# A change to a kernel

A Trainium2 kernel in raw Bass. Each change is traced through the code before it is run; then its result is given, and at the end why.

## The inputs

From the reference program:

~~~python
kernel_name = 'mk_macaron_d2_jaxref_r8_0a67de'
~~~

The reference program's inputs, by name, type and shape:

~~~text
L0_attn_hidden_states: float32 [16, 256, 256]
L0_attn_Wq: float32 [256, 1024]
L0_attn_Wk: float32 [256, 1024]
L0_attn_Wv: float32 [256, 2048]
L0_attn_Wg: float32 [256, 2048]
L0_attn_Ws: float32 [256, 1024]
L0_attn_Wo: float32 [2048, 256]
L0_attn_g_norm_weight: float32 [128]
L0_ffn_gate_w: float32 [64, 256]
L0_ffn_w_gate: float32 [64, 256, 128]
L0_ffn_w_up: float32 [64, 256, 128]
L0_ffn_w_down: float32 [64, 128, 256]
L1_attn_Wi: float32 [256, 256]
L1_attn_Wf: float32 [256, 256]
L1_attn_Wg: float32 [256, 256]
L1_attn_Wo: float32 [256, 256]
L1_attn_gnorm_w: float32 [256]
L1_ffn_lut: float32 [16]
L1_ffn_gate_idx: int32 [688, 256]
L1_ffn_up_idx: int32 [688, 256]
L1_ffn_down_idx: int32 [256, 688]
~~~

## The kernel

This version passes the check below. Parts that the changes do not touch are left out, as marked.

~~~python
import itertools
from contextlib import ExitStack
import concourse.bass as bass
from concourse import mybir
F32 = mybir.dt.float32
F32R = mybir.dt.float32r
U32 = mybir.dt.uint32
I32 = mybir.dt.int32
ALU = mybir.AluOpType
ACT = mybir.ActivationFunctionType
AX = mybir.AxisListType
P = 128
D = 256
DC = D // P
B, T = 16, 256
# ... lines 16 to 18 left out
H, DK, DV, M = 16, 64, 128, 64
INTER = 688
NLUT = 16
FT = -(-INTER // P)
FLAST = INTER - (FT - 1) * P
WIDE = DC * H * DV
LCOL = INTER * D // (P * B)
PIECE = 2048
# ... lines 27 to 30 left out
UP_AT = 64
GUW = TAIL + UP_AT + FLAST
class Mem:
# ... lines 34 to 38 left out
    def ps(self, name, shape):
        size = 1
        for n in shape[1:]:
            size *= n
        whole = self.ctx.enter_context(self.nc.psum_tensor(self.tag + name, [P, -(-size // 512) * 512], F32))
        part = whole[0:shape[0], 0:size]
        return part.rearrange("p (a b) -> p a b", b=shape[2]) if len(shape) == 3 else part
# ... lines 46 to 54 left out
    engine.nop(nofuse=True)
def flat_rows(matrix):
    return matrix.rearrange("a b -> (a b)").rearrange("(p c) -> p c", p=P)
def constants(nc, mem):
    c = {
        "ident": mem.sb("ident", [P, P]),
        "causal": mem.sb("causal", [P, 3, P]),
        "minus_half": mem.sb("minus_half", [P, 8]),
        "earlier": mem.sb("earlier", [P, P]),
# ... lines 64 to 71 left out
    with nc.Block(no_gpsimd_drain=True) as block:
        @block.gpsimd
        def _(pool):
            nc.gpsimd.memset(c["ident"][:, :], 0.0).then_inc(s_set, 1)
            nc.gpsimd.memset(c["causal"][:, :, :], 1.0).then_inc(s_set, 1)
# ... lines 77 to 105 left out
def moe_router(nc, cst, tag, past, x_src, gate_w, rows, fresh, slot_tok, counts):
# ... lines 107 to 113 left out
    NB = 6
    TRIPLES = (range(0, 3), range(3, 6), range(6, 8), range(8, 11), range(11, 14), range(14, 16))
    with ExitStack() as ctx:
        mem = Mem(nc, ctx, tag)
# ... lines 118 to 121 left out
        row = mem.sb("row", [P, R, 2, 2, ROW])
# ... lines 123 to 148 left out
        bank = [mem.ps(f"bank{k}", [P, 512]) for k in range(NB)]
# ... lines 150 to 174 left out
        def of_bank(table, k):
            ps, first, n, e4 = picked_bank(k)
# ... lines 177 to 199 left out
        with nc.Block(no_gpsimd_drain=True) as block:
# ... lines 201 to 251 left out
            def _(act):
# ... lines 253 to 287 left out
                for k in filter(by_sign, range(4 * len(TRIPLES))):
                    ps, first, n, e4 = picked_bank(k)
# ... lines 290 to 292 left out
                    nc.scalar.activation(of_bank(tbase[:, :], k), ps[:, :, P], ACT.Copy)
                    for r in range(n):
                        e = 4 * (first + r) + e4
                        sign = nc.scalar.activation(signs[:, rank(k) % 2, r, :], ps[:, r, 0:P], ACT.Sign, bias=cst["slot_half"][:, 0:1], scale=-1.0,
# ... lines 297 to 299 left out
            def _(pool):
# ... lines 301 to 303 left out
                nc.gpsimd.tensor_copy(local[:, :, P], cst["tile_base"][:, 0:1].to_broadcast([P, NG])).then_inc(base_set, 1)
                def scales(j):
# ... lines 306 to 311 left out
                    nc.gpsimd.tensor_scalar(mean[:, k, :], mv[:, k, :, 0], -1.0, None, ALU.mult).then_inc(shifted, 1)
                    pool.wait_ge(shifted, 2 * j + 2)
                    nc.gpsimd.tensor_tensor(out=rstd[:, k, :], in0=ve[:, k, :], in1=cst["minus_half"][:, 0:4],
                                            op=ALU.pow).then_inc(rstd_ok, 1)
                    pool.wait_ge(rstd_ok, j + 1)
                    nc.gpsimd.tensor_tensor(out=shift[:, k, :], in0=mean[:, k, :], in1=rstd[:, k, :],
                                            op=ALU.mult).then_inc(shift_ok, 1)
                def weigh(j):
                    pool.wait_ge(rden_ok, j + 1)
                    nc.gpsimd.tensor_tensor(out=row[:, j % R, :, :, :].rearrange("p u h c -> p (u h) c")[:, :, D:ROW], in0=ex[:, j % 2, :, :],
                                            in1=rden[:, j % 2, :].unsqueeze(2).to_broadcast([P, 4, E]), op=ALU.mult).then_inc(weights, 1)
# ... lines 323 to 329 left out
            def _(dve):
# ... lines 331 to 364 left out
                for j in range(NJ):
# ... lines 366 to 374 left out
                    for u in range(2):
                        dve.wait_ge(maskT[u], j + 1)
                        at = slice((2 * j + u) * P, (2 * j + u + 1) * P)
                        nc.vector.tensor_tensor_scan(cum[:, at], cst["causal"][:, 1, :], psM[u][:, :], 0.0,
                                                     ALU.mult, ALU.add).then_inc(keyed[u], 1)
# ... lines 380 to 385 left out
                for half in range(2):
                    own = slice(half * (NG // 2), (half + 1) * (NG // 2))
                    nc.vector.tensor_tensor(out=reached[:, own, :], in0=cst["slot_row"][:, :].unsqueeze(1).to_broadcast([P, NG // 2, CAP]),
# ... lines 389 to 391 left out
                    for g in range(own.start, own.stop):
                        nc.vector.scalar_tensor_tensor(out=holds[:, g, :], in0=cst["slot_row"][:, :], scalar=passed[:, g:g + 1],
                                                       in1=reached[:, g, :], op0=ALU.is_lt, op1=ALU.mult).then_inc(holds_ok, 1)
                for k in itertools.filterfalse(by_sign, range(4 * len(TRIPLES))):
                    ps, first, n, e4 = picked_bank(k)
# ... lines 397 to 399 left out
                    nc.vector.tensor_copy(of_bank(tbase[:, :], k), ps[:, :, P])
                    for r in range(n):
                        e = 4 * (first + r) + e4
                        under_slot = nc.vector.scalar_tensor_tensor(out=under[:, rank(k) % 2, r, :], in0=ps[:, r, 0:P], scalar=cst["slot_col"][:, 0:1],
                                                                    in1=cst["causal"][:, 1, :], op0=ALU.is_le, op1=ALU.mult,
# ... lines 405 to 410 left out
                for signed in (by_four[:, 0:split, 1], by_four[:, :, 3]):
                    nc.vector.tensor_scalar(signed, signed, 0.5, float(P // 2), ALU.mult, ALU.add).then_inc(halved, 1)
                nc.vector.tensor_scalar(fill[:, :], tbase[:, :], 0.0, cst["slot_pad"][:, 0:1], ALU.is_equal, ALU.mult).then_inc(filled, 1)
# ... lines 414 to 421 left out
            def _(pe):
                def turn(j):
                    for u in range(2):
# ... lines 425 to 427 left out
                        for h in range(2):
                            for c in range(DC):
                                nc.tensor.transpose(psT[u][:, c, h * P:(h + 1) * P], row[:, j % R, u, h, c * P:(c + 1) * P],
                                                    cst["ident"][:, :]).then_inc(turned[u], 1)
                def score(j):
                    for u in range(2):
# ... lines 434 to 436 left out
                        for h in range(2):
                            for c in range(DC):
                                mm = nc.tensor.matmul(psL[u][:, h, :], lnT[:, u, c, h * P:(h + 1) * P], gwT[:, c, :],
                                                      start=(c == 0), stop=(c == DC - 1))
                            mm.then_inc(logits[u], 1)
                pe.wait_ge(gw_here, 16)
                for c in range(DC):
                    nc.tensor.transpose(psG[:, c, :], gw_in[:, c * P:(c + 1) * P], cst["ident"][0:E, 0:E]).then_inc(gw_turned, 1)
# ... lines 445 to 448 left out
                for j in range(NJ):
                    if j + 1 < NJ:
                        score(j + 1)
                    for u in range(2):
# ... lines 453 to 455 left out
                        nc.tensor.transpose(psM[u][:, :], chosen[:, u, :, :].rearrange("p h e -> p (h e)"),
                                            cst["ident"][:, :]).then_inc(maskT[u], 1)
# ... lines 458 to 460 left out
                nc.tensor.matmul(psG[:, 0, 0:NG], cst["earlier"][:, :], local[:, :, P - 1], start=True, stop=True).then_inc(lo_ps, 1)
                for u in range(2):
                    pe.wait_ge(keyed[u], NJ)
                for k in range(4 * len(TRIPLES)):
                    ps, first, n, e4 = picked_bank(k)
# ... lines 466 to 470 left out
                    for r in range(n):
                        mm = nc.tensor.matmul(ps[:, r, :], holds[own, first + r, :], local[own, first + r, 0:P + 1], start=True, stop=True)
                    mm.then_inc(picked[by_sign(k)], 1)
        past.held.close()
    return mem
def moe_experts(nc, cst, tag, past, rows, w_gate, w_up, w_down, slot_tok, stream_a, stream_b, pool_dma, run, wide=None, scales_here=None, turns=None):
    U = 8
    V = 8
    W = 4
    AHEAD = 6
    with ExitStack() as ctx:
        mem = Mem(nc, ctx, tag)
# ... lines 483 to 490 left out
        psX = [mem.ps(f"psX{u}", [P, DC, CAP]) for u in range(2)]
        psH = [mem.ps(f"psH{u}", [P, 2, CAP]) for u in range(2)]
        psY = [mem.ps(f"psY{u}", [P, D]) for u in range(2)]
# ... lines 494 to 507 left out
        if groups:
            psW = [mem.ps(f"psW{u}", [P, 4 * P]) for u in range(2)]
# ... lines 510 to 519 left out
        def half_of(h):
            src, high, low, scale = pieces[h // 2]
            at = slice((h % 2) * (PIECE // 2), (h % 2 + 1) * (PIECE // 2))
            return stage[:, (h // 2) % 2, at], high[:, at], low[:, at], scale
        wgv = w_gate.rearrange("e (c p) f -> e p c f", p=P)
        wuv = w_up.rearrange("e (c p) f -> e p c f", p=P)
        with nc.Block(no_gpsimd_drain=True) as block:
# ... lines 527 to 561 left out
            def _(pe):
                def rows_turned(e):
# ... lines 564 to 567 left out
                    for c in range(DC):
                        nc.tensor.transpose(psX[u][:, c, :], xg[:, e % U, c * P:(c + 1) * P], cst["ident"][:, :]).then_inc(turned[u], 1)
                def hidden(e):
# ... lines 571 to 575 left out
                    for g, w in enumerate((wg, wu)):
                        for c in range(DC):
                            mm = nc.tensor.matmul(psH[u][:, g, :], w[:, e % V, c, :], xgT[:, u, c, :],
                                                  start=(c == 0), stop=(c == DC - 1))
                        mm.then_inc(hid[u], 1)
# ... lines 581 to 586 left out
                def turn_group(k):
                    high, low, srcs, ps = group_of(k)
# ... lines 589 to 591 left out
                    at = 0
                    for src in srcs:
                        rows, cols = src.shape
                        mm = nc.tensor.transpose(psW[k % 2][0:cols, at:at + rows], src, cst["ident"][0:rows, 0:rows])
                        at += rows
                    mm.then_inc(raw_turned, 1)
# ... lines 598 to 608 left out
            def _(act):
# ... lines 610 to 626 left out
                def group_high(k):
                    high, low, srcs, ps = group_of(k)
                    if low is not None:
                        act.wait_ge(raw_turned, k + 1)
                        nc.scalar.activation(high, ps, ACT.Copy).then_inc(high_ok, 1)
# ... lines 632 to 649 left out
            def _(dve):
                def low_part(h):
# ... lines 652 to 655 left out
                    else:
                        dve.wait_ge(scales_here, 16 * 2)
                        nc.vector.scalar_tensor_tensor(out=low, in0=raw, scalar=scale, in1=high, op0=ALU.mult,
                                                       op1=ALU.subtract).then_inc(piece_low, 1)
                def weighted(e):
# ... lines 661 to 664 left out
                    nc.vector.tensor_scalar(y[:, e % W, :], psY[u][:, :], xg[:, k, D + e:D + e + 1], 0.5, ALU.mult, ALU.mult).then_inc(y_ok[u], 1)
                def group_low(k):
                    high, low, srcs, ps = group_of(k)
                    if low is None:
                        dve.wait_ge(raw_turned, k + 1)
                        nc.vector.tensor_copy(high, ps).then_inc(left_ps, 1)
                    else:
                        dve.wait_ge(high_ok, 1 + sum(groups[i][1] is not None for i in range(k)))
                        nc.vector.tensor_tensor(out=low, in0=ps, in1=high, op=ALU.subtract).then_inc(left_ps, 1)
                for e in range(E):
# ... lines 675 to 678 left out
                    nc.vector.tensor_tensor(out=hT[:, u, :], in0=psH[u][:, 1, :], in1=sil[:, u, :],
                                            op=ALU.mult).then_inc(gated[u], 1)
# ... lines 681 to 698 left out
def attention(nc, cst, w, tag, past, stream_a, stream_b, x_out, second, zero_row, indices, looked_up):
    HQ = 4
    QPB = H // HQ
    TT = T // P
    NH = HQ // 2
    N = QPB * B
    with ExitStack() as ctx:
        mem = Mem(nc, ctx, tag)
# ... lines 707 to 713 left out
        lnT = mem.sb("lnT", [P, 2, DC, T], F32R)
        qT = mem.sb("qT", [P, NH, T])
        kT = mem.sb("kT", [P, NH, T])
        em = mem.sb("em", [P, TT, HQ * M])
        emT = mem.sb("emT", [P, NH, T])
        v = mem.sb("v", [P, 2, TT, HQ * DV])
        tg = mem.sb("tg", [P, TT, HQ * DV])
        rz = mem.sb("rz", [P, NH, T])
        at = mem.sb("at", [P, HQ, 3 * P])
        bt = at
        sq = mem.sb("sq", [P, TT * HQ * DV])
        okn = sq[:, 0:NH * T].rearrange("p (a t) -> p a t", a=NH)
        ez = sq[:, NH * T:2 * NH * T].rearrange("p (s m) -> p s m", m=M)
        mxs = mem.sb("mxs", [P, TT * HQ])
        sm = mem.sb("sm", [P, TT * HQ])
        es = mem.sb("es", [P, TT * HQ])
        pzT = mem.sb("pzT", [P, NH, T])
        ss = mem.sb("ss", [P, TT * HQ])
        ms = mem.sb("ms", [P, TT * HQ])
        orstd = mem.sb("orstd", [P, TT, HQ])
        o1 = mem.sb("o1", [P, TT, HQ * DV])
        o2 = o1
        oT = mem.sb("oT", [P, 2, HQ, T], F32R)
        index = mem.sb("index", [P, 3, LCOL], I32)
# ... lines 738 to 745 stand in the diff
                 "v_ps v_ok q_ps q_ok k_ps k_ok g_ps th_ok tg_ok s_ps sc_ok em_ok scan_ok rz_ok et_ps et_ok "
                 "at_ps at_ok ok_ps okn_ok okb_ps mx_ok sub_ok pe_ok sm_ok es_ok ezt_ps pzt_ok bt_ps bt_ok "
                 "ov_ps sq_ok ss_ok ms_ok orstd_ok o1_ok o2_ok ot_ps oth_ok otl_ok out_ps acc_ok "
                 "index_here picked looked looked_out zeroed")
        (x_here, x_out_done, xs_ok, xacc_ok, stats, moments, shifted, rstd_ok, ln_ok, ln_ps, lnTh_ok, lnTl_ok,
         v_ps, v_ok, q_ps, q_ok, k_ps, k_ok, g_ps, th_ok, tg_ok, s_ps, sc_ok, em_ok, scan_ok, rz_ok, et_ps, et_ok,
         at_ps, at_ok, ok_ps, okn_ok, okb_ps, mx_ok, sub_ok, pe_ok, sm_ok, es_ok, ezt_ps, pzt_ok, bt_ps, bt_ok,
         ov_ps, sq_ok, ss_ok, ms_ok, orstd_ok, o1_ok, o2_ok, ot_ps, oth_ok, otl_ok, out_ps, acc_ok,
         index_here, picked, looked, looked_out, zeroed) = (mem.sem(n) for n in names.split())
        av = stream_a[0:NTOK, :].rearrange("(b t p) d -> b p t d", t=TT, p=P)
        bv = stream_b[0:NTOK, :].rearrange("(b t p) d -> b p t d", t=TT, p=P)
        ov = x_out[0:NTOK, :].rearrange("(b t p) d -> b p t d", t=TT, p=P)
        def over_slots(stat):
            return stat[:, :].unsqueeze(2).to_broadcast([P, TT * HQ, M])
        def flat(a):
            return a.rearrange("p a b -> p (a b)")
        with nc.Block(no_gpsimd_drain=True) as block:
            @block.sync
            def _(sp):
# ... lines 765 to 782 left out
                for b in range(B):
                    if b + 1 < B:
                        load(b + 1)
                    for t in range(TT):
                        at = (TT * b + t) * P
                        sp.dma_start(second[at:at + P, :], zero_row).then_inc(zeroed, 16)
# ... lines 789 to 798 left out
            def _(pool):
# ... lines 800 to 802 left out
                def rstd_of_stream(b):
# ... lines 804 to 806 left out
                    nc.gpsimd.tensor_tensor(out=rstd[:, :], in0=ve[:, :], in1=cst["minus_half"][:, 0:TT], op=ALU.pow).then_inc(rstd_ok, 1)
# ... lines 808 to 812 left out
                def look_up(b, codes):
                    for c in codes:
                        if c == 0:
# ... lines 816 to 819 left out
                            nc.gpsimd.tensor_scalar(found[:, :, :], index[:, :, :], 0.0, w["lut"][:, 0:1],
                                                    ALU.is_equal, ALU.mult).then_inc(looked, 1)
                        else:
                            pool.wait_ge(looked, NLUT * b + c)
                            nc.gpsimd.tensor_scalar(pick[:, :, :], index[:, :, :], float(c), w["lut"][:, c:c + 1],
                                                    ALU.is_equal, ALU.mult).then_inc(picked, 1)
# ... lines 826 to 832 left out
                for n in range(N):
# ... lines 834 to 842 left out
                    nc.gpsimd.tensor_tensor(out=flat(orstd[:, :, :]), in0=ms[:, :], in1=cst["minus_half"][:, 0:TT * HQ], op=ALU.pow).then_inc(orstd_ok, 1)
                    pool.wait_ge(orstd_ok, n + 1)
                    pool.wait_ge(o1_ok, TT * n + TT)
                    for a in range(NH):
                        part = o1[:, :, :].rearrange("p t (h v) -> p t h v", v=DV)[:, :, 2 * a:2 * a + 2, :]
                        nc.gpsimd.tensor_tensor(out=part, in0=part, in1=orstd[:, :, 2 * a:2 * a + 2].unsqueeze(3).to_broadcast([P, TT, 2, DV]),
                                                op=ALU.mult).then_inc(o2_ok, 1)
            @block.scalar
            def _(act):
                def copy(out, in_, done, scale=1.0):
                    nc.scalar.activation(out, in_, ACT.Copy, scale=scale).then_inc(done, 1)
                def high_of_stream(b):
# ... lines 855 to 857 left out
                    copy(lnT[:, 0, :, :].rearrange("p c t -> p (c t)"), psC[0], lnTh_ok)
# ... lines 859 to 861 left out
                def query(m):
                    act.wait_ge(q_ps, m + 1)
                    copy(flat(qT[:, :, :]), psA[1 - m % 2], q_ok, scale=DK ** -0.5)
                def key(m):
                    act.wait_ge(k_ps, m + 1)
                    copy(flat(kT[:, :, :]), psA[m % 2], k_ok)
# ... lines 868 to 870 left out
                def turned_exps(m):
                    act.wait_ge(scan_ok, NH * m + NH)
                    if m > 0:
                        act.wait_ge(bt_ps, HQ * m)
                    copy(flat(emT[:, :, :]), psC[1], et_ok)
                def gate_tanh(m, t):
                    if m > 0:
                        act.wait_ge(o1_ok, TT * m)
# ... lines 879 to 893 left out
                for n in range(N):
                    ahead = n + 1 < N
                    if ahead:
# ... lines 897 to 901 left out
                    if ahead:
# ... lines 903 to 905 left out
                    if ahead:
# ... lines 907 to 910 left out
                    for t in range(TT):
                        if t == 0:
                            act.wait_ge(ov_ps, n + 1)
                        else:
                            act.wait_ge(o1_ok, TT * n + 1)
                        nc.scalar.activation(sq[:, t * HQ * DV:(t + 1) * HQ * DV], psD[:, t, :], ACT.Square).then_inc(sq_ok, 1)
                    if ahead:
# ... lines 918 to 921 left out
            def _(dve):
# ... lines 923 to 929 left out
                def normalise_stream(b):
                    dve.wait_ge(rstd_ok, b + 1)
                    for t in range(TT):
                        nc.vector.tensor_scalar(ln[:, t, :], xs[:, t, :], mv[:, t, 0:1], rstd[:, t:t + 1],
                                                ALU.subtract, ALU.mult).then_inc(ln_ok, 1)
                def low_of_stream(b):
                    dve.wait_ge(lnTh_ok, b + 1)
                    nc.vector.tensor_tensor(out=lnT[:, 1, :, :].rearrange("p c t -> p (c t)"), in0=psC[0],
# ... lines 938 to 941 left out
                        nc.vector.tensor_tensor(out=oT[:, 1, 2 * a:2 * a + 2, :].rearrange("p a t -> p (a t)"), in0=psD[:, a, :],
                                                in1=oT[:, 0, 2 * a:2 * a + 2, :].rearrange("p a t -> p (a t)"),
                                                op=ALU.subtract).then_inc(otl_ok, 1)
                def add_output(n):
                    dve.wait_ge(out_ps, n + 1)
                    dve.wait_ge(xacc_ok, n // QPB + 1)
                    if n > 0:
                        dve.wait_ge(acc_ok, n)
                    nc.vector.tensor_tensor(out=xacc[:, :, :].rearrange("p t d -> p (t d)"), in0=psC[0],
                                            in1=xacc[:, :, :].rearrange("p t d -> p (t d)"), op=ALU.add).then_inc(acc_ok, 1)
# ... lines 952 to 963 stand in the diff
                                                   op0=ALU.add, op1=ALU.mult).then_inc(tg_ok, 1)
                def gated_output(n, t):
                    nc.vector.tensor_tensor(out=o1[:, t, :], in0=psD[:, t, :], in1=tg[:, t, :], op=ALU.mult).then_inc(o1_ok, 1)
                def running_sum(m, a):
                    dve.wait_ge(et_ps, m + 1)
                    part = psC[1][:, a * T:(a + 1) * T]
                    nc.vector.tensor_tensor_scan(rz[:, a, :], cst["causal"][:, 1, 0:1].to_broadcast([P, T]), part, 0.0, ALU.mult, ALU.add).then_inc(scan_ok, 1)
                def invert(m, a):
                    dve.wait_ge(scan_ok, NH * m + a + 1)
                    nc.vector.reciprocal(rz[:, a, :], rz[:, a, :]).then_inc(rz_ok, 1)
                def squares(n):
                    dve.wait_ge(sq_ok, TT * n + TT)
                    nc.vector.reduce_sum(ss[:, :], sq.rearrange("p (s v) -> p s v", v=DV), axis=AX.X).then_inc(ss_ok, 1)
                    dve.wait_ge(ss_ok, n + 1)
                    dve.wait_ge(es_ok, n + 1)
                    nc.vector.scalar_tensor_tensor(out=ms[:, :], in0=ss[:, :], scalar=4.0 / DV, in1=es[:, :],
                                                   op0=ALU.mult, op1=ALU.add).then_inc(ms_ok, 1)
                moments_of_stream(0)
                normalise_stream(0)
                low_of_stream(0)
                clip(0)
                for a in range(NH):
# ... lines 986 to 995 stand in the diff
                    dve.wait_ge(ok_ps, n + 1)
                    dve.wait_ge(rz_ok, NH * n + NH)
                    nc.vector.tensor_tensor(out=flat(okn), in0=psC[0], in1=flat(rz[:, :, :]), op=ALU.mult).then_inc(okn_ok, 1)
                    if ahead:
                        clip(n + 1)
                    dve.wait_ge(okb_ps, n + 1)
                    nc.vector.reduce_max(mxs[:, :], psC[1].rearrange("p (s m) -> p s m", m=M), axis=AX.X).then_inc(mx_ok, 1)
                    dve.wait_ge(mx_ok, n + 1)
                    nc.vector.tensor_tensor(out=ez, in0=psC[1].rearrange("p (s m) -> p s m", m=M), in1=over_slots(mxs),
                                            op=ALU.subtract).then_inc(sub_ok, 1)
                    dve.wait_ge(pe_ok, n + 1)
                    nc.vector.reduce_sum(sm[:, :], ez, axis=AX.X).then_inc(sm_ok, 1)
                    dve.wait_ge(sm_ok, n + 1)
                    nc.vector.scalar_tensor_tensor(out=es[:, :], in0=sm[:, :], scalar=4.0 * EPS, in1=sm[:, :],
                                                   op0=ALU.mult, op1=ALU.mult).then_inc(es_ok, 1)
                    if q == 2 and b + 1 < B:
                        normalise_stream(b + 1)
                    if q == 1 and b + 1 < B:
                        moments_of_stream(b + 1)
                    dve.wait_ge(ezt_ps, n + 1)
# ... lines 1016 to 1022 stand in the diff
                        running_sum(n + 1, 1)
                        invert(n + 1, 0)
                        if (n + 1) % QPB == QPB - 1 and n + 2 < N:
                            low_of_stream((n + 1) // QPB + 1)
                        invert(n + 1, 1)
                    dve.wait_ge(ov_ps, n + 1)
                    dve.wait_ge(tg_ok, TT * n + TT)
                    gated_output(n, 1)
# ... lines 1031 to 1043 stand in the diff
            @block.tensor
            def _(pe):
                ident = cst["ident"][:, :]
                def turn_stream(b):
                    pe.wait_ge(ln_ok, TT * b + TT)
                    if b > 0:
                        pe.wait_ge(pzt_ok, QPB * b - 1)
                    for t in range(TT):
                        for c in range(DC):
                            mm = nc.tensor.transpose(psC[0][:, c * T + t * P:c * T + (t + 1) * P], ln[:, t, c * P:(c + 1) * P], ident)
                    mm.then_inc(ln_ps, 1)
                def project(name, dst, m, t, width, ready):
                    at_col = m % QPB * width
                    for c in range(DC):
                        mm = split_matmul(nc, dst, [lnT[:, part, c, t * P:(t + 1) * P] for part in range(2)],
                                          [w[name][part][:, c, at_col:at_col + width] for part in range(2)],
                                          c == 0, c == DC - 1)
                    if ready is not None:
                        mm.then_inc(ready, 1)
                def project_turned(name, dst, m, ready):
                    for a in range(NH):
                        col = (m % QPB * NH + a) * 2 * DK
                        for c in range(DC):
                            mm = split_matmul(nc, dst[:, a * T:(a + 1) * T], [w[name][part][:, c, col:col + 2 * DK] for part in range(2)],
                                              [lnT[:, part, c, :] for part in range(2)], c == 0, c == DC - 1)
                    mm.then_inc(ready, 1)
                def value(m, t):
# ... lines 1071 to 1076 left out
                    project("v", psA[m % 2], m, t, HQ * DV, v_ps)
                def slots(m):
                    if m > 0:
                        pe.wait_ge(tg_ok, TT * m)
                    bank = psA[1 - m % 2]
                    project("s", bank[:, 0:HQ * M], m, 0, HQ * M, None)
                    project("s", bank[:, HQ * M:2 * HQ * M], m, 1, HQ * M, s_ps)
# ... lines 1084 to 1088 left out
                    project_turned("k", psA[m % 2], m, k_ps)
                def gate(m, t):
                    if t == 0:
                        pe.wait_ge(q_ok, m + 1)
                    else:
                        pe.wait_ge(k_ok, m + 1)
                    project("g", psA[(1 - m % 2) if t == 0 else m % 2], m, t, HQ * DV, g_ps)
                def turn_exps(m):
                    pe.wait_ge(em_ok, m + 1)
                    for t in range(TT):
# ... lines 1099 to 1129 stand in the diff
                    for a in range(NH):
                        pe.wait_ge(at_ok, HQ * n + 2 * a + 2)
                        for i, (t, j) in enumerate(((0, 0), (1, 0), (1, 1))):
                            for h in (2 * a, 2 * a + 1):
                                r = (h % 2) * M
                                mm = nc.tensor.matmul(psC[0][r:r + M, a * T + t * P:a * T + (t + 1) * P], em[:, j, h * M:(h + 1) * M],
                                                      at[:, h, i * P:(i + 1) * P], start=(j == 0), stop=(j == t))
                    mm.then_inc(ok_ps, 1)
                def turn_back(n):
                    pe.wait_ge(okn_ok, n + 1)
                    pe.wait_ge(et_ok, n + 1)
                    for t in range(TT):
                        for a in range(NH):
                            mm = nc.tensor.transpose(psC[1][:, t * HQ * M + a * P:t * HQ * M + (a + 1) * P], okn[:, a, t * P:(t + 1) * P], ident)
                    mm.then_inc(okb_ps, 1)
                def turn_weights(n):
                    pe.wait_ge(pe_ok, n + 1)
                    for t in range(TT):
                        for a in range(NH):
                            mm = nc.tensor.transpose(psC[0][:, a * T + t * P:a * T + (t + 1) * P],
                                                     ez[:, t * HQ + 2 * a:t * HQ + 2 * a + 2, :].rearrange("p h m -> p (h m)"), ident)
                    mm.then_inc(ezt_ps, 1)
                def over_j(n):
# ... lines 1153 to 1155 left out
                    pe.wait_ge(bt_ok, HQ * n + HQ)
                    for h in range(HQ):
                        for i, (t, j) in enumerate(((0, 0), (1, 0), (1, 1))):
                            mm = nc.tensor.matmul(psD[:, t, h * DV:(h + 1) * DV], bt[:, h, i * P:(i + 1) * P],
                                                  v[:, n % 2, j, h * DV:(h + 1) * DV], start=(j == 0), stop=(j == t))
                    mm.then_inc(ov_ps, 1)
                def turn_output(n):
                    for a in range(NH):
                        pe.wait_ge(o2_ok, NH * n + a + 1)
                        for h in (2 * a, 2 * a + 1):
                            for t in range(TT):
                                mm = nc.tensor.transpose(psD[:, a, (h % 2) * T + t * P:(h % 2) * T + (t + 1) * P],
                                                         o2[:, t, h * DV:(h + 1) * DV], ident)
                        mm.then_inc(ot_ps, 1)
                def output(n):
                    pe.wait_ge(otl_ok, NH * n + NH)
                    for t in range(TT):
                        for h in range(HQ):
                            mm = split_matmul(nc, psC[0][:, t * D:(t + 1) * D], [oT[:, part, h, t * P:(t + 1) * P] for part in range(2)],
                                              [w["o"][part][:, n % QPB * HQ + h, :] for part in range(2)], h == 0, h == HQ - 1)
                    mm.then_inc(out_ps, 1)
                turn_stream(0)
                value(0, 0)
                slots(0)
                value(0, 1)
                query(0)
# ... lines 1182 to 1190 stand in the diff
                        value(n + 1, 0)
                    slots_read(n)
                    if ahead:
                        slots(n + 1)
                    turn_back(n)
                    if ahead:
                        value(n + 1, 1)
                        query(n + 1)
                    turn_weights(n)
                    if ahead:
                        turn_exps(n + 1)
                    if n > 0:
                        turn_output(n - 1)
                    if ahead:
                        key(n + 1)
                    scores_b(n)
                    if ahead:
                        gate(n + 1, 0)
                        if (n + 1) % QPB == QPB - 1 and n + 2 < N:
                            turn_stream((n + 1) // QPB + 1)
# ... lines 1211 to 1222 stand in the diff
        past.held.close()
    return mem
def gate_up_groups(w_gu, wguT):
    groups = []
    for c in range(DC):
        cols = slice(c * P, (c + 1) * P)
        whole = [w_gu[k][:, f, cols] for k in range(2) for f in range(FT - 1)]
        tails = [w_gu[0][0:FLAST, FT - 1, cols], w_gu[1][0:UP_AT - FLAST, FT - 1, cols], w_gu[1][0:FLAST, FT - 1, cols]]
        for first in range(0, len(whole), 4):
            srcs = whole[first:first + 4]
            at, end = first * P, (first + len(srcs)) * P
            if end == TAIL:
                srcs, end = srcs + tails, GUW
            groups.append((wguT[:, 0, c, at:end], wguT[:, 1, c, at:end], srcs, 0))
# ... lines 1237 to 1257 left out
def split_matmul(nc, out, lhs, rhs, first, last):
    nc.tensor.matmul(out, lhs[0], rhs[0], start=first, stop=False)
    nc.tensor.matmul(out, lhs[0], rhs[1], start=False, stop=False)
    return nc.tensor.matmul(out, lhs[1], rhs[0], start=False, stop=last)
def closing(nc, cst, tag, past, sources, x_out, wguT, wdT, whT, woT, norm_w):
# ... lines 1263 to 1265 left out
    SEQ = W // T
    with ExitStack() as ctx:
        mem = Mem(nc, ctx, tag)
# ... lines 1269 to 1288 left out
        pair = [[mem.ps(f"pair{k}{r}", [P, W]) for r in range(2)] for k in range(2)]
        psT = [mem.ps(f"psT{c}", [P, W]) for c in range(DC)]
        psY = [mem.ps(f"psY{k}", [P, 2 * D]) for k in range(2)]
# ... lines 1292 to 1317 left out
        with nc.Block() as block:
# ... lines 1319 to 1348 left out
            def _(pool):
# ... lines 1350 to 1352 left out
                def norm(stage, m):
# ... lines 1354 to 1358 left out
                    nc.gpsimd.tensor_tensor(out=rstd[:, stage, :], in0=ve[:, stage, :], in1=cst["minus_half"][:, 0:G],
                                            op=ALU.pow).then_inc(rstd_ok[stage], 1)
                def gates(m):
                    pool.wait_ge(tf_ok, DC * m + DC)
                    pool.wait_ge(o_ok, DC * SEQ * m)
                    nc.gpsimd.tensor_scalar(gate[:, :, :], tf[:, :, :], 0.5, 0.5, ALU.mult, ALU.add).then_inc(gate_ok, 1)
                    nc.gpsimd.tensor_scalar(rest[:, :, :], tf[:, :, :], -0.25, 0.25, ALU.mult, ALU.add).then_inc(rest_ok, 1)
                def values(m):
                    pool.wait_ge(rest_ok, m + 1)
                    pool.wait_ge(ai_ok, DC * m + DC)
                    nc.gpsimd.tensor_tensor(out=rest[:, :, :], in0=ai[:, :, :], in1=rest[:, :, :], op=ALU.mult).then_inc(val_ok, 1)
# ... lines 1370 to 1372 left out
                def norm_of_scan(m):
# ... lines 1374 to 1376 left out
                    nc.gpsimd.tensor_tensor(out=orstd[:, :], in0=ms[:, :], in1=cst["minus_half"][:, 0:G], op=ALU.pow).then_inc(orstd_ok, 1)
# ... lines 1378 to 1380 left out
                nc.gpsimd.tensor_scalar(nwh[:, :], nw[:, :], 0.5, None, ALU.mult).then_inc(nw_ok, 1)
# ... lines 1382 to 1396 left out
            def _(act):
# ... lines 1398 to 1401 left out
                def silu(stage, m, f):
                    act.wait_ge(gate_ps[stage], FT * m + f + 1)
                    bank = pair[ffn_pair(stage, f)][0]
                    nc.scalar.activation(sil[rows_of(f), stage // 2, f % 2, :], bank[0:rows_of(f).stop - rows_of(f).start, :],
# ... lines 1406 to 1410 left out
                def tanhs(m):
# ... lines 1412 to 1414 left out
                    for k, dst, ready, done in ((0, tf, f_ps, tf_ok), (1, ti, i_ps, ti_ok), (0, tg, g_ps, tg_ok)):
                        for c in range(DC):
                            act.wait_ge(ready, DC * m + c + 1)
                            nc.scalar.activation(dst[:, c, :], pair[k][c], ACT.Tanh, scale=0.5).then_inc(done, 1)
# ... lines 1419 to 1424 left out
                nc.scalar.activation(hT[32:UP_AT, 0, FT - 1, :].rearrange("p (g t) -> p g t", t=P),
                                     cst["ident"][32:UP_AT, :].unsqueeze(1).to_broadcast([UP_AT - 32, G, P]), ACT.Copy,
# ... lines 1427 to 1459 left out
            def _(dve):
# ... lines 1461 to 1466 left out
                def moments_of(stage, m):
                    if stage == IN:
                        dve.wait_ge(first_ok if m == 0 else added, 2 if m == 0 else m)
                    elif stage == MID:
# ... lines 1471 to 1478 left out
                def normalise(stage, m):
# ... lines 1480 to 1482 left out
                    for g in range(G):
                        nc.vector.tensor_scalar(ln[:, stage, g, :], x_of[stage][:, m % 2, g, :], mv[:, stage, g, 0:1],
                                                rstd[:, stage, g:g + 1], ALU.subtract, ALU.mult).then_inc(ln_ok[stage], 1)
# ... lines 1486 to 1490 left out
                def gated(stage, m, f):
# ... lines 1492 to 1497 left out
                    bank = pair[ffn_pair(stage, f)][1 if f < FT - 1 else 0]
                    nc.vector.tensor_tensor(out=hs[to, stage // 2, f % 2, :], in0=bank[n, :], in1=sil[n, stage // 2, f % 2, :],
                                            op=ALU.mult).then_inc(h_ok[stage], 1)
# ... lines 1501 to 1506 left out
                def result(stage, m, k):
# ... lines 1508 to 1517 left out
                    nc.vector.scalar_tensor_tensor(out=out.rearrange("p g d -> p (g d)"), in0=psY[k], scalar=0.5,
                                                   in1=x_of[stage][:, m % 2, 2 * k:2 * k + 2, :].rearrange("p g d -> p (g d)"),
                                                   op0=ALU.mult, op1=ALU.add).then_inc(res_ok[stage], 1)
                def gate_inputs(m):
                    for k, t, a, ready, free, done in ((1, ti, ai, ti_ok, val_ok, ai_ok), (0, tg, ag, tg_ok, pT_ok, ag_ok)):
                        if m > 0:
                            dve.wait_ge(free, m if k == 1 else DC * m)
                        for c in range(DC):
                            dve.wait_ge(ready, DC * m + c + 1)
                            nc.vector.scalar_tensor_tensor(out=a[:, c, :], in0=t[:, c, :], scalar=1.0, in1=pair[k][c],
                                                           op0=ALU.add, op1=ALU.mult).then_inc(done, 1)
                def scans(m):
# ... lines 1530 to 1534 left out
                    for c in range(DC):
                        for b in range(SEQ):
                            at = slice(b * T, (b + 1) * T)
                            nc.vector.tensor_tensor_scan(o[:, c, at], gate[:, c, at], rest[:, c, at], 0.0, ALU.mult, ALU.add).then_inc(o_ok, 1)
                def weighted(m):
# ... lines 1540 to 1543 left out
                    for c in range(DC):
                        nc.vector.scalar_tensor_tensor(out=pT[:, c, :], in0=ag[:, c, :], scalar=nwh[:, c:c + 1], in1=o[:, c, :],
                                                       op0=ALU.mult, op1=ALU.mult).then_inc(pT_ok, 1)
                def mean_square(m):
                    dve.wait_ge(ss_ps, m + 1)
                    nc.vector.tensor_scalar(ms[:, :], psT[0][:, 0:G], 1.0 / D, EPS, ALU.mult, ALU.add).then_inc(ms_ok, 1)
                def mixed(m, k):
# ... lines 1551 to 1553 left out
                    for g in (2 * k, 2 * k + 1):
                        dve.wait_ge(out_ps, 2 * m + g // 2 + 1)
                        nc.vector.scalar_tensor_tensor(out=x3[:, m % 2, g, :], in0=psY[g // 2][:, (g % 2) * D:(g % 2 + 1) * D],
                                                       scalar=orstd[:, g:g + 1], in1=x2[:, m % 2, g, :],
                                                       op0=ALU.mult, op1=ALU.add).then_inc(res_ok[MID], 1)
# ... lines 1559 to 1563 left out
                for i in range(U + 3):
                    first, mid, last, done = unit(i, 0), unit(i, 1), unit(i, 2), unit(i, 3)
                    for f in range(FT):
# ... lines 1567 to 1570 left out
                        if f == 0 and done is not None:
                            result(OUT, done, 0)
                            result(OUT, done, 1)
# ... lines 1574 to 1613 left out
            def _(pe):
# ... lines 1615 to 1621 left out
                def turn(stage, m, sums):
# ... lines 1623 to 1625 left out
                    for c in range(DC):
                        for g in range(G):
                            mm = nc.tensor.transpose(psT[c][:, g * P:(g + 1) * P], ln[:, stage, g, c * P:(c + 1) * P], cst["ident"][:, :])
                    mm.then_inc(ln_ps[stage], 1)
                def product(dst, weights, stage, ready):
                    for c in range(DC):
                        mm = split_matmul(nc, dst, [weights(part, c) for part in range(2)],
                                          [lnT[:, stage, part, c, :] for part in range(2)], c == 0, c == DC - 1)
                    mm.then_inc(ready, 1)
                def gate_up(stage, m, f):
                    banks = pair[ffn_pair(stage, f)]
                    if f == 0:
                        pe.wait_ge(lnT_lo[stage], DC * m + DC)
                    if f < FT - 1:
                        product(banks[0], lambda part, c: wguT[:, part, c, f * P:(f + 1) * P], stage, gate_ps[stage])
                        product(banks[1], lambda part, c: wguT[:, part, c, UPS + f * P:UPS + (f + 1) * P], stage, up_ps[stage])
                    else:
                        product(banks[0][0:GUW - TAIL, :], lambda part, c: wguT[:, part, c, TAIL:GUW], stage, gate_ps[stage])
                def down(stage, m, k):
                    pe.wait_ge(h_lo[stage], FT * m + FT - 1)
                    for g in (2 * k, 2 * k + 1):
# ... lines 1647 to 1653 left out
                        for part in range(2):
                            mm = nc.tensor.matmul(dst, hT[0:UP_AT + FLAST, 0, FT - 1, g * P:(g + 1) * P],
                                                  wdT[0:UP_AT + FLAST, part, FT - 1, :], start=False, stop=(part == 1))
                    mm.then_inc(down_ps[stage], 1)
                def project(m, which, k, ready):
                    for fc in range(DC):
                        product(pair[k][fc], lambda part, c: whT[:, part, which, c, fc * P:(fc + 1) * P], MID, ready)
                def sums(m):
                    pe.wait_ge(osum_ok, m + 1)
                    psT_free(m)
                    for g in range(G):
                        mm = nc.tensor.matmul(psT[0][:, g:g + 1], osq[:, 0, g * P:(g + 1) * P], cst["causal"][:, 1, 0:1],
                                              start=True, stop=True)
                    mm.then_inc(ss_ps, 1)
                def mix(m):
                    pe.wait_ge(pT_ok, DC * m + DC)
                    for k in range(2):
                        for g in (2 * k, 2 * k + 1):
                            for c in range(DC):
                                mm = nc.tensor.matmul(psY[k][:, (g % 2) * D:(g % 2 + 1) * D], pT[:, c, g * P:(g + 1) * P], woT[:, c, :],
                                                      start=(c == 0), stop=(c == DC - 1))
                        mm.then_inc(out_ps, 1)
                turn(IN, 0, 0)
                for i in range(U + 2):
# ... lines 1678 to 1681 left out
                    for f in range(FT):
                        if first is not None:
                            if f >= 2:
                                pe.wait_ge(h_ok[IN], FT * first + f - 1)
                            elif first > 0:
# ... lines 1687 to 1732 left out
def macaron(nc, x, Wq, Wk, Wv, Wg, Ws, Wo, g_norm, gate_w, w_gate, w_up, w_down,
            Wi1, Wf1, Wg1, Wo1, gnorm1, lut, gate_idx, up_idx, down_idx, out):
    rows = nc.dram_tensor("rows", [NTOK + P, ROW], F32, kind="Internal").ap()
# ... lines 1736 to 1740 left out
    looked_up = [nc.dram_tensor(f"looked_up{k}", idx.shape, F32, kind="Internal").ap()
                 for k, idx in enumerate((gate_idx, up_idx, down_idx))]
    with ExitStack() as ctx:
        mem = Mem(nc, ctx)
        slot_tok = mem.sb("slot_tok", [P, E], U32)
        pool_dma = [mem.sem(f"got{k}") for k in range(8)], mem.sem2("added")
        cst = constants(nc, mem)
        with ExitStack() as inner:
            wmem = Mem(nc, inner)
            w = attention_weights(nc, wmem, g_norm, lut)
            past = moe_router(nc, cst, "r1_", Mem(nc, ctx), x, gate_w, rows, (stream_a, stream_b), slot_tok, counts)
# ... lines 1752 to 1754 left out
            for name, src in (("q", Wq), ("k", Wk), ("s", Ws), ("v", Wv), ("g", Wg), ("o", Wo)):
# ... lines 1756 to 1758 left out
                for r in range(cut):
                    at = slice(r * PIECE, (r + 1) * PIECE)
                    pieces.append((src[:, r * rows_each:(r + 1) * rows_each, :], wide[name][0][:, at], wide[name][1][:, at],
# ... lines 1762 to 1814 left out
~~~

## The check

Each version is built for the chip and then run in the instruction-level simulator with its race detector on. The run must end, and the outputs must be finite and agree with the reference within bounds. A version can fail by a data race, a semaphore race, a deadlock, NaN or inf, wrong values, a read of memory that it has not written, or a refusal by the build. The simulator fills memory that was never written with NaN and refuses most reads of bytes that still belong to an earlier tile.

## Change 1, to the kernel above

~~~diff
--- before.py
+++ after.py
@@ -738,8 +738,9 @@
         pick = mem.sb("pick", [P, 3, LCOL])
         found = mem.sb("found", [P, 3, LCOL])
         psA = [mem.ps(f"psA{k}", [P, 512]) for k in range(2)]
-        psB = [mem.ps(f"psB{k}", [P, 512]) for k in range(2)]
-        psC = [mem.ps(f"psC{k}", [P, 512]) for k in range(2)]
+        psBC = mem.ps("psB", [P, 3, 512])
+        psB = [psBC[:, k, :] for k in range(2)]
+        psC = [mem.ps("psC0", [P, 512]), psBC[:, 2, :]]
         psD = mem.ps("psD", [P, 2, 512])
         psO = [psD[:, k, :] for k in range(2)]
         names = ("x_here x_out_done xs_ok xacc_ok stats moments shifted rstd_ok ln_ok ln_ps lnTh_ok lnTl_ok "
@@ -952,12 +953,20 @@
                 def clip(m):
                     dve.wait_ge(s_ps, m + 1)
                     nc.vector.tensor_scalar(flat(em[:, :, :]), psA[1 - m % 2], -32.0, 32.0, ALU.max, ALU.min).then_inc(sc_ok, 1)
-                def masked(n, heads, ps_ready, done, late=psB):
-                    for h in heads:
-                        dve.wait_ge(ps_ready, HQ * n + h + 1)
-                        bank = psB[h] if h < 2 else late[h - 2]
+                def masked_first(m, h):
+                    dve.wait_ge(at_ps, HQ * m + HQ)
+                    if h < 3:
+                        scores = psBC[:, h, 0:3 * P].rearrange("p (a i) -> p a i", i=P)
+                    else:
+                        scores = psBC[:, :, 3 * P:4 * P]
+                    nc.vector.tensor_tensor(out=at[:, h, :].rearrange("p (a i) -> p a i", i=P), in0=scores, in1=cst["causal"][:, :, :],
+                                            op=ALU.mult).then_inc(at_ok, 1)
+                def masked_second(n):
+                    for h in range(HQ):
+                        dve.wait_ge(bt_ps, HQ * n + h + 1)
+                        bank = psB[h] if h < 2 else psO[h - 2]
                         nc.vector.tensor_tensor(out=at[:, h, :], in0=bank[:, 0:3 * P],
-                                                in1=cst["causal"][:, :, :].rearrange("p a i -> p (a i)"), op=ALU.mult).then_inc(done, 1)
+                                                in1=cst["causal"][:, :, :].rearrange("p a i -> p (a i)"), op=ALU.mult).then_inc(bt_ok, 1)
                 def gate(m, t):
                     dve.wait_ge(th_ok, TT * m + t + 1)
                     nc.vector.scalar_tensor_tensor(out=tg[:, t, :], in0=tg[:, t, :], scalar=1.0, in1=psA[(1 - m % 2) if t == 0 else m % 2],
@@ -986,10 +995,10 @@
                     running_sum(0, a)
                 for a in range(NH):
                     invert(0, a)
-                masked(0, (0, 1), at_ps, at_ok)
                 gate(0, 0)
                 gate(0, 1)
-                masked(0, (2, 3), at_ps, at_ok)
+                for h in range(HQ):
+                    masked_first(0, h)
                 for n in range(N):
                     b, q = divmod(n, QPB)
                     ahead = n + 1 < N
@@ -1016,7 +1025,7 @@
                     nc.vector.tensor_tensor(out=flat(pzT[:, :, :]), in0=psC[0], in1=flat(rz[:, :, :]), op=ALU.mult).then_inc(pzt_ok, 1)
                     if n > 0:
                         low_of_output(n - 1)
-                    masked(n, range(HQ), bt_ps, bt_ok, psO)
+                    masked_second(n)
                     if ahead:
                         dve.wait_ge(pzt_ok, n + 1)
                         running_sum(n + 1, 0)
@@ -1031,13 +1040,14 @@
                     dve.wait_ge(sq_ok, TT * n + 1)
                     gated_output(n, 0)
                     if ahead:
-                        masked(n + 1, (0, 1), at_ps, at_ok)
+                        masked_first(n + 1, 0)
+                        masked_first(n + 1, 1)
                         gate(n + 1, 0)
+                        masked_first(n + 1, 2)
+                        masked_first(n + 1, 3)
                         gate(n + 1, 1)
                     if n > 0:
                         add_output(n - 1)
-                    if ahead:
-                        masked(n + 1, (2, 3), at_ps, at_ok)
                     squares(n)
                 low_of_output(N - 1)
                 add_output(N - 1)
@@ -1099,31 +1109,34 @@
                         for a in range(NH):
                             mm = nc.tensor.transpose(psC[1][:, a * T + t * P:a * T + (t + 1) * P], em[:, t, a * P:(a + 1) * P], ident)
                     mm.then_inc(et_ps, 1)
-                def causal_scores(lhs, rhs, h, ready, late=psB):
-                    a, r = h // 2, (h % 2) * DK
-                    bank = psB[h] if h < 2 else late[h - 2]
-                    nc.tensor.matmul(bank[:, 0:2 * P], lhs[r:r + DK, a, 0:P], rhs[r:r + DK, a, 0:T], start=True, stop=True)
-                    nc.tensor.matmul(bank[:, 2 * P:3 * P], lhs[r:r + DK, a, P:T], rhs[r:r + DK, a, P:T],
-                                     start=True, stop=True).then_inc(ready, 1)
-                def scores_a(m, heads):
-                    for h in heads:
-                        if h < 2:
-                            if m > 0:
-                                pe.wait_ge(bt_ok, HQ * m - 1 + h)
-                            pe.wait_ge(k_ok, m + 1)
-                            pe.wait_ge(q_ok, m + 1)
+                def scores_a(m):
+                    pe.wait_ge(k_ok, m + 1)
+                    pe.wait_ge(q_ok, m + 1)
+                    pe.wait_ge(et_ok, m + 1)
+                    if m > 0:
+                        pe.wait_ge(bt_ok, HQ * (m - 1) + 2)
+                    for h in range(HQ):
+                        a, r = h // 2, (h % 2) * DK
+                        if h < 3:
+                            nc.tensor.matmul(psBC[:, h, 0:2 * P], kT[r:r + DK, a, 0:P], qT[r:r + DK, a, 0:T], start=True, stop=True)
+                            mm = nc.tensor.matmul(psBC[:, h, 2 * P:3 * P], kT[r:r + DK, a, P:T], qT[r:r + DK, a, P:T], start=True, stop=True)
                         else:
-                            pe.wait_ge(at_ok, HQ * m + h - 1)
-                        causal_scores(kT, qT, h, at_ps)
+                            for i, (t, j) in enumerate(((0, 0), (1, 0), (1, 1))):
+                                mm = nc.tensor.matmul(psBC[:, i, 3 * P:4 * P], kT[r:r + DK, a, j * P:(j + 1) * P],
+                                                      qT[r:r + DK, a, t * P:(t + 1) * P], start=True, stop=True)
+                        mm.then_inc(at_ps, 1)
                 def scores_b(n):
                     pe.wait_ge(pzt_ok, n + 1)
                     pe.wait_ge(et_ok, n + 1)
+                    pe.wait_ge(at_ok, HQ * n + HQ)
                     for h in range(HQ):
-                        if h < 2:
-                            pe.wait_ge(at_ok, HQ * n + h + 3)
-                        elif n > 0:
+                        if h == 2 and n > 0:
                             pe.wait_ge(otl_ok, NH * n)
-                        causal_scores(emT, pzT, h, bt_ps, psO)
+                        a, r = h // 2, (h % 2) * DK
+                        bank = psB[h] if h < 2 else psO[h - 2]
+                        nc.tensor.matmul(bank[:, 0:2 * P], emT[r:r + DK, a, 0:P], pzT[r:r + DK, a, 0:T], start=True, stop=True)
+                        nc.tensor.matmul(bank[:, 2 * P:3 * P], emT[r:r + DK, a, P:T], pzT[r:r + DK, a, P:T],
+                                         start=True, stop=True).then_inc(bt_ps, 1)
                 def slots_read(n):
                     if n > 1:
                         pe.wait_ge(acc_ok, n - 1)
@@ -1182,9 +1195,8 @@
                 key(0)
                 turn_exps(0)
                 gate(0, 0)
-                scores_a(0, (0, 1))
                 gate(0, 1)
-                scores_a(0, (2, 3))
+                scores_a(0)
                 for n in range(N):
                     ahead = n + 1 < N
                     if ahead:
@@ -1211,12 +1223,10 @@
                         gate(n + 1, 1)
                     over_j(n)
                     if ahead:
-                        scores_a(n + 1, (0, 1))
+                        scores_a(n + 1)
                     if n > 0:
                         pe.wait_ge(lnTl_ok, min((n + 1) // QPB + (2 if (n + 1) % QPB == QPB - 1 else 1), B))
                         output(n - 1)
-                    if ahead:
-                        scores_a(n + 1, (2, 3))
                 turn_output(N - 1)
                 pe.wait_ge(acc_ok, N - 1)
                 output(N - 1)
~~~

### Trace

1. The diff, hunk by hunk.
 - PSUM: `psBC` is one tensor of three banks. `psB[0..1]` are its banks 0 and 1, `psC[1]` is its bank 2, and `psC[0]` is a separate bank.
 - DVE: `masked` becomes `masked_first` (heads 0 to 2 in columns 0:384 of banks 0 to 2, head 3 in columns 384:512 of all three) and `masked_second` (`psB`, then `psO`).
 - DVE prologue: four `masked_first` calls after both gates.
 - DVE loop: `masked_second(n)`, then `masked_first(n + 1, ...)` interleaved with the gates and ahead of `add_output(n - 1)`.
 - PE: `causal_scores` goes. `scores_a(m)` does four heads behind `k_ok`, `q_ok`, `et_ok`, `bt_ok`. `scores_b` waits for `at_ok` once and for `otl_ok` at head 2.
 - PE prologue and loop: a single `scores_a`, placed before `output(n - 1)`.

2. Allocation. `ps` gives `[P, 1536]` and the rearrange with `b=shape[2]` = 512 gives [P, 3, 512]. Banks: `psA` 2, `psBC` 3, `psC0` 1, `psD` 2, which is 8. Before it was 2+2+2+2 = 8. Each slice `psBC[:, k, :]` is 2 KiB, one bank. Uses such as `psC[1].rearrange("p (s m) -> p s m", m=M)` and `psC[1][:, a * T:...]` work on a [P, 512] pattern. The space fits exactly.

3. Shapes and layout. Head 1: `psBC[:, 1, 0:2 * P]` holds j=0 against t=0,1, and `2 * P:3 * P` holds j=1, t=1. Head 3 uses i=0,1,2 for (t,j) = (0,0),(1,0),(1,1), the same three blocks, with `kT` at j and `qT` at t. `a, r` = (1, 64). `scores` is [P, 3, 128] in both branches; `at[:, h, :]` rearranges to [P, 3, 128], and `causal` is [P, 3, P]. The values match `slots_read`, which takes block i from `at[:, h, i * P:(i + 1) * P]`.

4. Legality. Does a DVE read across three banks break a rule? The Trainium skill's advanced-details page says that one instruction may read several PSUM banks on trn2. There is one PSUM input, `causal` being in SBUF. Each matmul output stays in one bank: 256 columns, or 128. Each group is one matmul with `start=True, stop=True`. Head 3's start clears the bits of a bank that holds heads 0 to 2, but the PSUM page says that only bits are cleared, not data, and nothing accumulates there afterwards. Closed.

5. Bank 2 now serves two purposes: `psC[1]` and the first scores. Who is still reading it when `scores_a(m)` writes? The exps of m are put there by `turn_exps(m)`, read by `running_sum(m, 0)` and `(m, 1)`, then by the ACT copy in `turned_exps(m)`, which first does `act.wait_ge(scan_ok, NH * m + NH)` and increments `et_ok`. `scores_a(m)` waits `pe.wait_ge(et_ok, m + 1)`. For m=0: `scan_ok` 2, `et_ok` 1. For m=5: `scan_ok` 12, `et_ok` 6. The earlier pair of reads of `turn_back(m - 1)`, max and subtract, precede `pe_ok` m, for which `turn_weights` waits before `turn_exps(m)`. Both readers are done.

6. Who overwrites bank 2 next? `turn_back(n)`, after `slots_read(n)`, whose a=1 pass waits for `at_ok` 4n+4, so all four `masked_first(n, ·)` reads are finished. It also waits for `okn_ok`. Ordered.

7. Banks 0 and 1. `scores_b(n)` writes them behind `pe.wait_ge(at_ok, HQ * n + HQ)`: 4 for n=0, 64 for n=15 if four heads of each of 16 trips are counted, and N = 4·16 = 64 trips ends at 256. That covers head 3's columns in both banks. The next `scores_a(m)` waits `bt_ok` 4(m-1)+2, which counts heads 0 and 1 of `masked_second(m - 1)`, the only readers of `psB`; heads 2 and 3 read `psO`. `over_j(m - 1)` just before has in any case waited for `bt_ok` 4(m-1)+4.

8. Can PE write a bank while DVE reads it? `masked_first` waits for `at_ps` 4m+4. Only the last matmul of each head increments, but the TensorE page states that matmuls finish in program order, so the fourth increment covers all. After it PE runs `output(n - 1)` in `psC[0]`, another bank. In `masked_second`, head h waits for `bt_ps` 4n+h+1, and each head has a bank to itself. ACT reads bank 2 for `turned_exps(n + 1)` while DVE may be in other banks or in `invert`, which is SBUF. No collision found.

9. The `at`/`bt` buffer. `masked_second(n)` overwrites what `slots_read(n)` reads; `bt_ps` of `scores_b(n)` follows that on PE. `masked_first(n + 1, h)` overwrites what `over_j(n)` reads; its `at_ps` comes from `scores_a(n + 1)` after `over_j(n)`. `slots_read` at a=0 waits for `at_ok` 4n+2, heads 0 and 1 in order. Safe.

10. `otl_ok`. Previously heads 2 and 3 each waited `NH * n`; now head 2 alone does, and head 3 follows on the same queue. `psO` is then free of `low_of_output(n - 1)`, which supplies NH·n. Closed.

11. Does the new `et_ok` wait form a cycle? Trip n: PE reaches `scores_a(n + 1)` after `over_j(n)`. It needs `et_ok` n+2, hence `running_sum(n + 1, ·)`, which stands on DVE after `masked_second(n)` and before `masked_first(n + 1, 0)`, and `bt_ps` 4(n+1) from `scores_b(n)`, already issued. The ACT loop order is partly left out. If `turned_exps` stood after the squares, those need `ov_ps` n+1 and `o1_ok` 2n+1; DVE does `gated_output(n, 1)` and `(n, 0)` before `masked_first`. If it stood after `gate_tanh(n + 1, t)`, that needs `o1_ok` 2(n+1) and `g_ps`, and PE issues both gates before `over_j`. No printed ACT wait hangs on `at_ps` or `at_ok` of n+1.

12. The rest of the ring. DVE passes `masked_first(n + 1, 0..1)`, then `gate(n + 1, 0)` on `th_ok`, then heads 2 and 3, `gate(n + 1, 1)`, then `add_output(n - 1)`, which waits for `out_ps` n. PE gives that in `output(n - 1)` after `scores_a(n + 1)`, whose waits precede everything here. `lnTl_ok` comes from `low_of_stream`, earlier on DVE. Prologue: `running_sum(0, ·)` precedes the first masks, so `et_ok` 1 is reachable; `scores_a(0)` follows both gates. Last trip: `ahead` is false on both engines, so 256 `at_ps` and 256 `at_ok` match. No cycle.

13. `kT` and `qT`: the copies for m+1 wait for `k_ps` and `q_ps` m+2, from PE work after `scores_a(m)`. No early overwrite.

14. Weighing. The riskiest new access is the first scores in bank 2, shared with the turned exps; `pe.wait_ge(et_ok, m + 1)` closes it before, and `at_ok` 4n+4 in `slots_read` after. The remaining doubt is the unseen ACT order behind `et_ok`. The forecast is a pass.

Verdict before the run: it passes the check (chance of passing: 88 in 100).

### Result

The version failed with a data race.

~~~text
PsumBankConflict: PSUM bank conflict (core 0): PE WRITE(a_psB) and the earlier PE WRITE(a_psB) both use PSUM bank 2, partitions 0-31, and nothing orders them: the earlier instruction is PE instruction #729 and engine PE is only synchronized with PE instructions through #715. PSUM collision: two Tensor Engine matmuls from different row tiles (stationary operands at SBUF partitions 0 and 64, tiling mode 64x128) write the same PSUM bank quadrant (partitions 0-127 and 0-127) without ordering. The PE array runs different row tiles of one tiling mode concurrently; on trn2 this is NRT error 1004 (PSUM_COLLISION) at 4 or more fp32 columns per matmul and silently wrong sums at 1-2 columns.
Prior Instruction I-11988 :  PE Matmult out=[dt.float32@a_psB_set+256:[[1536, 128], [1, 128]]] in=[dt.float32@a_qT_set+128:[[512, 64], [1, 128]], dt.float32@a_kT_set+128:[[512, 64], [1, 128]]] start_tensor_calc=True stop_tensor_calc=True tile_size=(64, 128) tile_position=(0, 0)  update:S[a_at_ps]++1
Current Instruction I-11993 :  PE Matmult out=[dt.float32@a_psB_set+384:[[1536, 128], [1, 128]]] in=[dt.float32@a_qT_set+33024:[[512, 64], [1, 128]], dt.float32@a_kT_set+33024:[[512, 64], [1, 128]]] start_tensor_calc=True stop_tensor_calc=True tile_size=(64, 128) tile_position=(64, 0) 
~~~

## Trying a fix

The message names two PE writes of `a_psB` in PSUM bank 2. The earlier starts at element 256, stationary operand at partition 0: head 0's second matmul. The current one starts at 384 with operand offset 33024 = 64·512 + 256, so partition 64, `a` = 1: head 3's `i` = 0. Both land in `psBC[:, 0, :]`, behind the two banks of `psA`. PE is synchronized only through #715, the earlier write is #729. The change's line writing `psBC[:, i, 3 * P:4 * P]` set this off: previously every head had its own bank. Head 2 likewise meets head 3 in `psBC[:, 2, :]`; head 1 shares its row tile. Queue order does not separate row tiles. A repair can order head 3 after heads 0 and 2. Waiting once for three `at_ps` increments covers both and keeps the layout; `scores_b` already waits for `at_ok`.

~~~diff
--- before.py
+++ after.py
@@ -1122,4 +1122,5 @@
                             mm = nc.tensor.matmul(psBC[:, h, 2 * P:3 * P], kT[r:r + DK, a, P:T], qT[r:r + DK, a, P:T], start=True, stop=True)
                         else:
+                            pe.wait_ge(at_ps, HQ * m + HQ - 1)
                             for i, (t, j) in enumerate(((0, 0), (1, 0), (1, 1))):
                                 mm = nc.tensor.matmul(psBC[:, i, 3 * P:4 * P], kT[r:r + DK, a, j * P:(j + 1) * P],
~~~

Before head 3, `at_ps` has received 4m increments from earlier calls and three from heads 0 to 2: 3 at m = 0, 255 at m = 63. The wait therefore ends after head 2's last matmul. Only earlier PE work feeds it, so it adds no cycle, and head 3's own increment follows it. DVE still finds 4m + 4. The remaining risk is a second fault hidden behind this one, such as the partly unseen ACT order behind `et_ok`. Chance of passing: 88 in 100.

The patched version passed the check.

The pass confirms that ordering head 3 behind heads 0 to 2 removes the conflict; the version was not run on a chip. It cures the fault and keeps the layout. It orders a little more than the rule asks: block `i` = 0 needs only head 0, and `i` = 1 needs no wait of its own. The try's "previously every head had its own bank" is false: with `late=psB`, heads 0 and 2 shared `psB[0]`, heads 1 and 3 `psB[1]`.

## Why change 1 failed

The deciding rule is on the Trainium skill's PSUM page: different row tiles must not access one bank at the same time, and software must order them. Disjoint columns do not help. Before the change, `psB[h]` and `late[h - 2]` kept heads 0 and 2 (`r` = 0) in one bank and heads 1 and 3 (`r` = 64) in the other.

The hazard is real on a chip; whether this pair overlaps in time was not run.

The trace in hindsight. Step 8 went wrong. It asks "Can PE write a bank while DVE reads it?", adds the reads by ACT, and ends "No collision found." PE against PE was never tested; "matmuls finish in program order" is used there only for the increment. That order makes the last increment sound, but it does not stop two row tiles running at once.

Step 4 had the sharing in hand, "Head 3's start clears the bits of a bank that holds heads 0 to 2", and tested only the bits. Step 3 had computed `a, r` = (1, 64). Setting that beside `r` = 0 for heads 0 and 2 shows the conflict, with no `wait_ge` inside the head loop.

Step 14 consequently names the wrong risk, the `et_ok` handoff of bank 2 of `psBC`. The patched version passed with that handoff unchanged.

To carry over. When a change packs matmul outputs into a shared PSUM bank and the operands have fewer than 128 rows, list the start partition of each operand per bank. Writes from two different row tiles of one tiling mode into the same quadrant of one bank need an order that a semaphore wait or an explicit drain gives, since disjoint columns and queue order do not order them.
